# A change to a kernel

A Trainium2 kernel in raw Bass. Each change is traced through the code before it is run; then its result is given, and at the end why.

## The inputs

From the reference program:

~~~python
kernel_name = 'mk_perceiver_d1_seqx_r4_1ae3d5'
~~~

The reference program's inputs, by name, type and shape:

~~~text
x: float32 [2, 64, 256]
ctx_1024: float32 [2, 1024, 256]
L0_xattn_Wq: float32 [256, 1024]
L0_xattn_Wkv: float32 [256, 2048]
L0_xattn_null_key: float32 [64]
L0_xattn_null_value: float32 [64]
L0_xattn_Wout: float32 [1024, 256]
L0_xattn_bout: float32 [256]
L0_attn_Wq: float32 [256, 256]
L0_attn_Wk: float32 [256, 256]
L0_attn_Wv: float32 [256, 512]
L0_attn_Wg: float32 [256, 512]
L0_attn_Wgk1: float32 [256, 16]
L0_attn_Wgk2: float32 [16, 256]
L0_attn_bgk2: float32 [256]
L0_attn_Wo: float32 [512, 256]
L0_attn_g_norm_weight: float32 [128]
L0_ffn_wg: float32 [256, 8]
L0_ffn_fc1_w: float32 [8, 1024, 256]
L0_ffn_fc1_b: float32 [8, 1024]
L0_ffn_fc2_w: float32 [8, 1024, 256]
L0_ffn_fc2_b: float32 [8, 256]
L0_ffn_ln_gamma: float32 [256]
L0_ffn_ln_beta: float32 [256]
~~~

## The kernel

This version passes the check below. Parts that the changes do not touch are left out, as marked.

~~~python
from contextlib import ExitStack
import numpy as np
import concourse.bass as bass
from concourse import mybir
F32 = mybir.dt.float32
F32R = mybir.dt.float32r
U32 = mybir.dt.uint32
ALU = mybir.AluOpType
ACT = mybir.ActivationFunctionType
AX = mybir.AxisListType
P = 128
B, S, D = 2, 64, 256
NK = 1024
# ... lines 14 to 26 stand in the diff
GATE_NORM = 16.0
E, FH = 8, 1024
FC = FH // P
N_TOK = B * S
CAP = 2 * int(1.25 * ((N_TOK + E - 1) // E))
SLOTS = 64
# ... lines 33 to 39 stand in the diff
    t = np.arange(P)
    c[:, C_EYE:C_EYE + P] = np.eye(P)
# ... lines 42 to 49 stand in the diff
        cols = t[right]
        same = block[:, None] == block[None, cols]
        c[:, C_MASK + n * 64:C_MASK + (n + 1) * 64] = same & ~right[:, None]
        u, at = t[:, None], t[None, :]
        in_right = (u >= edge[None, :]) & (u <= at)
# ... lines 55 to 58 left out
def block_kernel(nc, a, out):
    with ExitStack() as whole:
        def sem(name):
            return whole.enter_context(nc.semaphore(name))
        def alloc(stack, name, shape, dt=F32):
            return stack.enter_context(nc.sbuf_tensor(name, shape, dt))
        ps = whole.enter_context(nc.psum_tensor("ps", [P, 8, 512], F32))
        def keep(name, shape, dt=F32):
            return alloc(whole, name, shape, dt)
        const = keep("const", [P, C_WIDTH])
        eye = const[:, C_EYE:C_EYE + P]
# ... lines 70 to 77 stand in the diff
        xn = keep("xn", [P, D])
        xnT = keep("xnT", [P, DC, P])
        bout = keep("bout", [P, D])
        gamma = keep("gamma", [P, D])
        beta = keep("beta", [P, D])
        gnorm = keep("gnorm", [P, LDV])
        stat = keep("stat", [P, 4, 16])
# ... lines 85 to 87 left out
        w_lg = keep("w_lg", [P, DC, LH * LDV])
        w_lo = keep("w_lo", [P, LH, D])
        w_gk1 = keep("w_gk1", [P, DC, LR])
        w_gk2 = keep("w_gk2", [32, LH * LDK])
        w_route = keep("w_route", [P, DC, E])
# ... lines 93 to 127 stand in the diff
        for e in range(E):
            w1.append(keep(f"w1_{e}", [P, DC, FH]))
            w2.append(keep(f"w2_{e}", [P, FC, D]))
        lin = ExitStack()
        lqT = alloc(lin, "lqT", [P, 2, 2, P])
        lkT = alloc(lin, "lkT", [P, 2, P])
        lowT = alloc(lin, "lowT", [32, P])
        gate = alloc(lin, "gate", [P, 4, LH * LDK])
        lv = alloc(lin, "lv", [P, LH * LDV])
# ... lines 137 to 143 stand in the diff
        lstat = alloc(lin, "lstat", [P, 4, LH])
        lin.close()
        moe = whole
        rt = alloc(moe, "rt", [P, 16, 8])
# ... lines 148 to 152 left out
        xd = alloc(moe, "xd", [P, DC, E * SLOTS])
        hid = alloc(moe, "hid", [P, FH])
        hu = alloc(moe, "hu", [P, FC, 2, CAP])
        ht = alloc(moe, "ht", [P, FC, 2, CAP])
        hT = alloc(moe, "hT", [P, 2, FC, 2, SLOTS])
# ... lines 158 to 167 stand in the diff
        ld_small = sem("ld_small")
        ld_exp = [sem(f"ld_exp{e}") for e in range(E)]
        st_out = sem("st_out")
        dve_seq = sem("dve_seq")
        act_seq = sem("act_seq")
        var_ready = sem("var_ready")
        rstd_ready = sem("rstd_ready")
        xn_ready = sem("xn_ready")
# ... lines 176 to 181 stand in the diff
        nk_tanh = sem("nk_tanh")
        null_psum = sem("null_psum")
        null_ready = sem("null_ready")
        wk_high = sem("wk_high")
        wk_ready = sem("wk_ready")
        ctxT_high = sem("ctxT_high")
# ... lines 188 to 193 stand in the diff
        el_ready = sem("el_ready")
# ... lines 195 to 205 stand in the diff
        low_ready = sem("low_ready")
        logit_psum = sem("logit_psum")
        qk_psum = sem("qk_psum")
        qk_ready = sem("qk_ready")
# ... lines 210 to 224 left out
        lr_ready = sem("lr_ready")
# ... lines 226 to 250 left out
        out_ready = sem("out_ready")
        units = [(b, c, g) for b in range(B) for c in range(NC) for g in range(G)]
        NU = len(units)
        STEPS = NU * KT
# ... lines 255 to 260 stand in the diff
            def load_chunk(n):
                b, c = n // NC, n % NC
# ... lines 263 to 286 stand in the diff
            sp.dma_start(gnorm[:], rows("gnorm")).then_inc(ld_small, 16)
            sp.dma_start(b1[:], a["b1"]).then_inc(ld_small, 16)
            for e in range(E):
                half = SLOTS * (e % 2)
                sp.dma_start(b2[half:half + SLOTS, e // 2, :],
                             a["b2"][e:e + 1, :].broadcast_to([SLOTS, D])).then_inc(ld_small, 16)
            sp.dma_start(w_v[:], a["Wkv"][:, INNER:2 * INNER].rearrange("(c p) n -> p c n", p=P)).then_inc(ld_wv, 16)
            sp.dma_start(w_out[:], chunked("Wout")).then_inc(ld_wv, 16)
            load_chunk(2)
            sp.dma_start(w_lq[:], chunked("lWq")).then_inc(ld_lin, 16)
            sp.dma_start(w_lk[:], chunked("lWk")).then_inc(ld_lin, 16)
            sp.dma_start(w_lv[:], chunked("lWv")).then_inc(ld_lin, 16)
            sp.dma_start(w_lg[:], chunked("lWg")).then_inc(ld_lin, 16)
            sp.dma_start(w_lo[:], chunked("lWo")).then_inc(ld_lin, 16)
# ... lines 301 to 315 stand in the diff
                    sp.wait_ge(wo_psum, 1)
                sp.dma_start(w1[e][:], a["fc1T"][e].rearrange("(c p) n -> p c n", p=P)).then_inc(ld_exp[e], 16)
                sp.dma_start(w2[e][:], a["fc2"][e].rearrange("(c p) n -> p c n", p=P)).then_inc(ld_exp[e], 16)
            sp.wait_ge(out_ready, 1)
            sp.dma_start(out, fin[:, 2, :]).then_inc(st_out, 16)
# ... lines 321 to 343 stand in the diff
            def link(ins):
                seq[0] += 1
                ins.then_inc(act_seq, 1)
                act.wait_ge(act_seq, seq[0])
# ... lines 348 to 377 stand in the diff
                if s >= NE:
                    act.wait_ge(esum_ready, s - NE + 1)
                    act.wait_ge(mix_done, s - NE + 1)
                nc.scalar.activation(ex[:, r], ps[:, S_BANK + s % 2], ACT.Exp, scale=DH ** -0.5)
                nc.scalar.activation(ex_h[:, r], ps[:, S_BANK + s % 2], ACT.Exp, scale=DH ** -0.5).then_inc(e_ready, 1)
                if s + KT < STEPS:
# ... lines 384 to 391 stand in the diff
            link(nc.scalar.activation(gate[:, 0], ps[:, 3, 0:D], ACT.Abs))
            link(nc.scalar.activation(gate[:, 1], gate[:, 0], ACT.Exp, scale=-1.0))
            nc.scalar.activation(gate[:, 2], gate[:, 1], ACT.Ln, bias=1.0).then_inc(gln_ready, 1)
# ... lines 395 to 397 left out
            for pair in range(2):
                act.wait_ge(dec_psum, pair + 1)
                bank = (6, 2)[pair]
                src = ps[:, bank:bank + 2, :].rearrange("p a n -> p (a n)")[:, 0:NL * P]
                nc.scalar.activation(decay[:, pair].rearrange("p l t -> p (l t)"), src, ACT.Exp,
                                     scale=1.0 / GATE_NORM).then_inc(dec_ready, 1)
            act.wait_ge(g_psum, 1)
            nc.scalar.activation(silu[:, 0], ps[:, 5], ACT.Tanh, scale=0.5).then_inc(gtanh_ready, 1)
# ... lines 406 to 412 left out
            nc.scalar.activation(rt[:, 2], rt[:, 1], ACT.Exp, accum_out=rt[:, 3, 0:1]).then_inc(rexp_ready, 1)
            act.wait_ge(xd_psum, 2)
            copy(xd[:, 1], ps[:, 5], xd_ready)
            for n in range(E // 2):
# ... lines 417 to 421 left out
                for half in range(2):
# ... lines 423 to 425 left out
                    nc.scalar.activation(ht[:, 4 * half:4 * half + 4], hu[:, 4 * half:4 * half + 4], ACT.Tanh,
                                         scale=0.5).then_inc(ht_ready, 1)
# ... lines 428 to 431 left out
        def _(dve):
            V = nc.vector
            seq = [0]
            def link(ins):
                seq[0] += 1
                ins.then_inc(dve_seq, 1)
                dve.wait_ge(dve_seq, seq[0])
            def norm_stats(n, src):
                link(V.bn_stats(stat[:, n, 0:6], src))
                link(V.bn_aggr(stat[:, n, 6:8], stat[:, n, 0:6]))
                V.tensor_scalar(stat[:, n, 8:9], stat[:, n, 7:8], LN_EPS, None, ALU.add).then_inc(var_ready, 1)
            def normalise(n, dst, src):
                dve.wait_ge(rstd_ready, n + 1)
                return V.tensor_scalar(dst, src, stat[:, n, 6:7], stat[:, n, 9:10], ALU.subtract, ALU.mult)
# ... lines 446 to 495 stand in the diff
                r = s % NE
                dve.wait_ge(e_ready, s + 1)
# ... lines 498 to 537 stand in the diff
            for r in range(2):
                rows = slice(64 * r, 64 * r + 64)
                V.tensor_scalar(lqT[rows, :, r, :], qk[rows, 0], LDK ** -0.5, None, ALU.mult).then_inc(qk_ready, 1)
            V.tensor_copy(lkT[:], qk[:, 1]).then_inc(qk_ready, 1)
# ... lines 542 to 545 left out
            for pair in range(2):
                dve.wait_ge(dec_ready, pair + 1)
                V.tensor_tensor(kx[:, pair], decay[:, pair],
                                lkT[:, pair].unsqueeze(1).broadcast_to([P, NL, P]), ALU.mult).then_inc(kx_ready, 1)
                for n, half in enumerate(LEVELS):
# ... lines 551 to 558 stand in the diff
            for n, half in enumerate(LEVELS):
                dve.wait_ge(lev_psum, 2 + n // 2)
                src = ps[:, (1, 6, 7)[n // 2], 256 * (n % 2):256 * (n % 2) + 256].rearrange("p (h m l) -> p h m l", h=LH, l=half)
                mask = const[:, C_MASK + 64 * n:C_MASK + 64 * n + 64].bitcast(U32).rearrange("p (m l) -> p m l", l=half)
                mask = mask.unsqueeze(1).broadcast_to([P, LH, 64 // half, half])
# ... lines 564 to 572 left out
            V.scalar_tensor_tensor(out=lo[:, 1].rearrange("p (h d) -> p h d", d=LDV),
                                   in0=silu[:, 1].rearrange("p (h d) -> p h d", d=LDV), scalar=0.5,
                                   in1=gnorm[:].unsqueeze(1).broadcast_to([P, LH, LDV]), op0=ALU.mult,
                                   op1=ALU.mult).then_inc(v_ready, 1)
            dve.wait_ge(sq_ready, 1)
            link(V.tensor_reduce(lstat[:, 0], lo[:, 0].rearrange("p (h d) -> p h d", d=LDV), AX.X, ALU.add))
            V.tensor_scalar(lstat[:, 1], lstat[:, 0], 1.0 / LDV, LN_EPS, ALU.mult, ALU.add).then_inc(ms_ready, 1)
            dve.wait_ge(lr_ready, 1)
# ... lines 581 to 584 left out
            V.tensor_tensor(lo[:, 0], lo[:, 2], lo[:, 1], ALU.mult).then_inc(lo_ready, 1)
# ... lines 586 to 589 left out
            V.tensor_tensor(x2[:], x2[:], beta[:], ALU.add).then_inc(x2_ready, 1)
# ... lines 591 to 611 left out
            V.scalar_tensor_tensor(out=onehot[:], in0=slot_no, scalar=slot[1], in1=onehot[:], op0=ALU.is_equal,
                                   op1=ALU.add).then_inc(oh_ready, 1)
# ... lines 614 to 619 left out
            link(V.tensor_scalar(rt[:, 13, 0:2], rt[:, 11, 0:2], rt[:, 12, 2:3], None, ALU.mult))
            dve.wait_ge(xd_psum, 1)
            V.tensor_copy(xd[:, 0], ps[:, 3]).then_inc(xd_ready, 1)
            dve.wait_ge(oh_ready, 1)
            link(V.tensor_scalar(gated[:], slot_no, slot[0], rt[:, 13, 0:1], ALU.is_equal, ALU.mult))
# ... lines 625 to 631 stand in the diff
                    dve.wait_ge(hidT_psum, 2 * n + half + 1)
                    if n >= 1:
                        dve.wait_ge(hT_ready, 2 * (n - 1) + half + 1)
                    bias = b1[:, 2 * n:2 * n + 2, chunks].rearrange("p e c -> p c e").unsqueeze(3)
                    V.tensor_tensor(hu[:, chunks],
                                    ps[:, 6 + half].rearrange("p (c e s) -> p c e s", c=4, e=2)[:, :, :, 0:CAP],
                                    bias.broadcast_to([P, 4, 2, CAP]), ALU.add).then_inc(hu_ready, 1)
                for half in range(2):
# ... lines 640 to 643 left out
                    V.scalar_tensor_tensor(out=hT[:, n % 2, chunks, :, 0:CAP], in0=ht[:, chunks], scalar=1.0,
                                           in1=hu[:, chunks], op0=ALU.add, op1=ALU.mult).then_inc(hT_ready, 1)
            def rows_out(n):
# ... lines 647 to 649 left out
                V.scalar_tensor_tensor(out=ysb[:, n % 2], in0=ps[:, 2, 0:D], scalar=0.5, in1=b2[:, n],
                                       op0=ALU.mult, op1=ALU.add).then_inc(y_ready, 1)
# ... lines 652 to 660 left out
            dve.wait_ge(c_psum, E // 2)
# ... lines 662 to 666 left out
            V.tensor_tensor(fin[:, 2], fin[:, 0], x2[:], ALU.add).then_inc(out_ready, 1)
        @block.tensor
        def _(pe):
            MM = nc.tensor.matmul
# ... lines 671 to 675 left out
            def split_product(dst, lhs, rhs, start, stop):
                parts = [(0, 0), (0, 1), (1, 0)]
                for m, (i, j) in enumerate(parts):
# ... lines 679 to 706 stand in the diff
                b, c, g = units[u]
                n = b * NC + c
                pe.wait_ge(el_ready, s + 1)
                pe.wait_ge(ctx_ready, n + 1)
                if b == 1 and c == 0 and t == 0:
                    pe.wait_ge(mixT_ready, DC * (g + 1))
                for half in range(DC):
                    cols = slice(half * P, (half + 1) * P)
                    last = split_product(ps[:, mix_bank(half, g)], [x[:, n % 2, t, cols] for x in (ctx_h, ctx_l)],
# ... lines 716 to 760 stand in the diff
                for c in range(DC):
                    last = MM(ps[:, 1 + j // 4, (j % 4) * P:(j % 4 + 1) * P], w_q[:, c, j * P:(j + 1) * P],
# ... lines 763 to 770 stand in the diff
                last = MM(ps[0:H, 3, 0:P], null_kt[:, j], qT[:, j], start=j == 0, stop=j == NPAIR - 1)
# ... lines 772 to 801 stand in the diff
            for w, weight in enumerate((w_lq, w_lk)):
                for j in range(2):
                    for c in range(DC):
                        last = MM(ps[:, 1, (2 * w + j) * P:(2 * w + j + 1) * P], weight[:, c, j * P:(j + 1) * P],
# ... lines 806 to 808 left out
            MM(ps[:, 3, 0:LH * LDK], lowT[0:LR + 1], w_gk2[0:LR + 1], start=True, stop=True).then_inc(logit_psum, 1)
# ... lines 810 to 816 left out
            for pair in range(2):
                bank = (6, 2)[pair]
                lhs = gate[:, 3, pair * P:(pair + 1) * P]
                MM(ps[:, bank], lhs, const[:, C_DECAY:C_DECAY + 512], start=True, stop=True)
# ... lines 821 to 837 stand in the diff
            pe.wait_ge(v_ready, 1)
            for h in range(LH):
                last = MM(ps[:, 2, h * LDV:(h + 1) * LDV], att[:, h], lv[:, h * LDV:(h + 1) * LDV], start=True,
# ... lines 841 to 856 left out
            MM(ps[:, 2, 0:2 * E], strict, pick[:].rearrange("p k e -> p (k e)"), start=True, stop=False,
               skip_group_check=True)
            MM(ps[:, 2, E:2 * E], ones, pick[:, 0], start=False, stop=True, skip_group_check=True).then_inc(loc_psum, 1)
            pe.wait_ge(oh_ready, 1)
            for c in range(DC):
                MM(ps[:, (3, 5)[c]], xn[:, c * P:(c + 1) * P], onehot[:], start=True, stop=True).then_inc(xd_psum, 1)
# ... lines 863 to 893 left out
            def combine(n):
# ... lines 895 to 897 left out
                MM(ps[:, 4, 0:D], gatedT[:, n], ysb[:, n % 2], start=n == 0, stop=n == E // 2 - 1).then_inc(c_psum, 1)
# ... lines 899 to 924 left out
def kernel(**inputs):
# ... lines 926 to 935 left out
    null_k = np.zeros((P, NPAIR, H), np.float32)
    null_v = np.zeros((H, INNER), np.float32)
    for h in range(H):
        rows = slice(DH * (h % 2), DH * (h % 2) + DH)
# ... lines 940 to 952 left out
~~~

## The check

Each version is built for the chip and then run in the instruction-level simulator with its race detector on. The run must end, and the outputs must be finite and agree with the reference within bounds. A version can fail by a data race, a semaphore race, a deadlock, NaN or inf, wrong values, a read of memory that it has not written, or a refusal by the build. The simulator fills memory that was never written with NaN and refuses most reads of bytes that still belong to an earlier tile.

## Change 1, to the kernel above

~~~diff
--- before.py
+++ after.py
@@ -14,13 +14,14 @@
 H, DH = 16, 64
 INNER = H * DH
 DC = D // P
-CK = 512
+CK = 256
 NC = NK // CK
 KT = CK // P
 G = 2
 HG = H // G
 PG = HG // 2
 NPAIR = H // 2
+PK = PG // KT
 LH, LDK, LDV, LR = 4, 64, 128, 16
 LEVELS = [32, 16, 8, 4, 2, 1]
 NL = len(LEVELS)
@@ -33,7 +34,7 @@
 LN_EPS = 1e-5
 GATE_EPS = 1.1920929e-07
 assert B * S == P and CAP <= SLOTS
-C_EYE, C_STRICT, C_ONES, C_IOTA8, C_ROWONE, C_MASK, C_DECAY, C_SLOT = 0, 128, 256, 384, 392, 400, 784, 1552
+C_EYE, C_ONES, C_STRICT, C_IOTA8, C_MASK, C_DECAY, C_SLOT = 0, 128, 256, 384, 392, 776, 1544
 C_WIDTH = C_SLOT + E * SLOTS
 def shape_constants():
     c = np.zeros((P, C_WIDTH), np.float32)
@@ -42,8 +43,6 @@
     c[:, C_STRICT:C_STRICT + P] = t[:, None] < t[None, :]
     c[:, C_ONES:C_ONES + P] = 1.0
     c[:, C_IOTA8:C_IOTA8 + E] = np.arange(E)
-    c[:, C_ROWONE] = LN_EPS
-    c[:, C_ROWONE + 1] = -0.5
     for n, half in enumerate(LEVELS):
         block, right = t // (2 * half), t // half % 2 == 1
         edge = block * 2 * half + half
@@ -70,8 +69,8 @@
         strict = const[:, C_STRICT:C_STRICT + P]
         ones = const[:, C_ONES:C_ONES + P]
         iota8 = const[:, C_IOTA8:C_IOTA8 + E]
-        minus_half = const[:, C_ROWONE + 1:C_ROWONE + 2]
         slot_no = const[:, C_SLOT:C_SLOT + E * SLOTS]
+        minus_half = keep("minus_half", [P, LH])
         x0 = keep("x0", [P, D])
         x1 = keep("x1", [P, D])
         x2 = keep("x2", [P, D])
@@ -93,35 +92,38 @@
         b1 = keep("b1", [P, E, FC])
         b2 = keep("b2", [P, E // 2, D])
         attn_a = ExitStack()
+        w_k_stage = alloc(attn_a, "w_k_stage", [P, G, DC, INNER // G])
+        stage_t = alloc(attn_a, "stage_t", [P, 2, DC, CK])
+        stage_n = alloc(attn_a, "stage_n", [P, 2, KT, D])
+        w_k_h = alloc(attn_a, "w_k_h", [P, G, DC, INNER // G], F32R)
+        w_k_l = alloc(attn_a, "w_k_l", [P, G, DC, INNER // G], F32R)
         ctxT_h = alloc(attn_a, "ctxT_h", [P, 2, DC, CK], F32R)
         ctxT_l = alloc(attn_a, "ctxT_l", [P, 2, DC, CK], F32R)
-        w_k_h = alloc(attn_a, "w_k_h", [P, DC, INNER], F32R)
-        w_k_l = alloc(attn_a, "w_k_l", [P, DC, INNER], F32R)
-        stage_t = alloc(attn_a, "stage_t", [P, 2, DC, CK])
-        stage_n = alloc(attn_a, "stage_n", [P, 2, KT, D])
-        keys = alloc(attn_a, "keys", [P, 2 * PG, CK])
+        keys = alloc(attn_a, "keys", [P, 2, PK, CK])
+        keys_h = alloc(attn_a, "keys_h", [P, 2, PG, CK], F32R)
+        keys_l = alloc(attn_a, "keys_l", [P, 2, PG, CK], F32R)
         ctx_h = alloc(attn_a, "ctx_h", [P, 2, KT, D], F32R)
         ctx_l = alloc(attn_a, "ctx_l", [P, 2, KT, D], F32R)
         NE = 4
-        ex = alloc(attn_a, "ex", [P, NE, CK])
-        ex_h = alloc(attn_a, "ex_h", [P, NE, CK], F32R)
-        ex_l = alloc(attn_a, "ex_l", [P, NE, CK], F32R)
-        q_blk = alloc(attn_a, "q_blk", [P, NPAIR, B, P])
+        ex = alloc(attn_a, "ex", [P, NE, 512])
+        ex_h = alloc(attn_a, "ex_h", [P, NE, 512], F32R)
+        ex_l = alloc(attn_a, "ex_l", [P, NE, 512], F32R)
+        q_h = alloc(attn_a, "q_h", [P, NPAIR, B, P], F32R)
+        q_l = alloc(attn_a, "q_l", [P, NPAIR, B, P], F32R)
+        alloc(attn_a, "unused", [P, 1024])
         attn_b = ExitStack()
         w_v = alloc(attn_b, "w_v", [P, DC, INNER])
         w_out = alloc(attn_b, "w_out", [P, FC, D])
         mixT = alloc(attn_b, "mixT", [P, DC, H, B, S])
         ex_sum = alloc(attn_b, "ex_sum", [P, H, B, S])
         w_q = mixT[:, 0].rearrange("p h b s -> p (h b s)").rearrange("p (c n) -> p c n", c=DC)
-        null_v = alloc(attn_b, "null_v", [H, INNER])
+        null_v = alloc(attn_b, "null_v", [P, INNER])
         null_k = alloc(attn_b, "null_k", [P, NPAIR, H])
         null_kt = alloc(attn_b, "null_kt", [P, NPAIR, H])
-        null_ex = alloc(attn_b, "null_ex", [H, P])
+        null_ex = alloc(attn_b, "null_ex", [P, P])
         qT = alloc(attn_b, "qT", [P, NPAIR, P])
-        mixed = alloc(attn_b, "mixed", [P, INNER])
         mixedT = alloc(attn_b, "mixedT", [P, FC, P])
-        den = alloc(attn_b, "den", [P, H])
-        w_k_stage = keys[:, 2 * PG - 4:2 * PG, :].rearrange("p (g c) n -> p g c n", g=G)
+        share = alloc(attn_b, "share", [P, G, PG, P])
         attn_b.close()
         attn_a.close()
         w1, w2 = [], []
@@ -137,7 +139,7 @@
         silu = alloc(lin, "silu", [P, 2, LH * LDV])
         decay = alloc(lin, "decay", [P, 2, NL, P])
         kx = alloc(lin, "kx", [P, 2, NL, P])
-        qx = alloc(lin, "qx", [P, 2, 2, NL, 64])
+        qx = alloc(lin, "qx", [P, 2, NL, 2, 64])
         att = alloc(lin, "att", [P, LH, P])
         lo = alloc(lin, "lo", [P, 3, LH * LDV])
         loT = alloc(lin, "loT", [P, LH, P])
@@ -158,10 +160,15 @@
         ysb = alloc(moe, "ysb", [P, 2, D])
         fin = alloc(moe, "fin", [P, 3, D])
         ld_x = sem("ld_x")
+        ld_eye = sem("ld_eye")
         ld_const = sem("ld_const")
+        ld_row = sem("ld_row")
+        half_ready = sem("half_ready")
+        q_high = sem("q_high")
         ld_wq = sem("ld_wq")
-        ld_wk = [sem(f"ld_wk{g}") for g in range(G)]
+        ld_wk = [[sem(f"ld_wk{g}{d}") for d in range(DC)] for g in range(G)]
         ld_ctx = [sem(f"ld_ctx{n}") for n in range(B * NC)]
+        ld_ctxT = [sem(f"ld_ctxT{n}") for n in range(B * NC)]
         ld_null = sem("ld_null")
         ld_wv = sem("ld_wv")
         ld_lin = sem("ld_lin")
@@ -176,6 +183,7 @@
         xnT_psum = sem("xnT_psum")
         xnT_ready = sem("xnT_ready")
         zero_ready = sem("zero_ready")
+        zero_ql = sem("zero_ql")
         q_psum = sem("q_psum")
         q_tanh = sem("q_tanh")
         q_ready = sem("q_ready")
@@ -188,6 +196,7 @@
         ctxT_ready = sem("ctxT_ready")
         ctx_ready = sem("ctx_ready")
         k_psum = sem("k_psum")
+        k_tanh = sem("k_tanh")
         k_ready = sem("k_ready")
         s_psum = sem("s_psum")
         e_ready = sem("e_ready")
@@ -195,11 +204,10 @@
         esum_ready = sem("esum_ready")
         mix_done = sem("mix_done")
         mixT_ready = sem("mixT_ready")
+        mixT_half = sem("mixT_half")
         den_psum = sem("den_psum")
         o_psum = sem("o_psum")
         o_ready = sem("o_ready")
-        oT_psum = sem("oT_psum")
-        oT_ready = sem("oT_ready")
         wo_psum = sem("wo_psum")
         x1_ready = sem("x1_ready")
         low_psum = sem("low_psum")
@@ -255,6 +263,10 @@
         def mix_bank(half, g):
             return 2 * half + g
         K_BANK, S_BANK = 4, 6
+        def den_bank(g):
+            return (4, 6)[g]
+        def value_bank(g):
+            return (5, 7)[g]
         block = whole.enter_context(nc.Block())
         @block.sync
         def _(sp):
@@ -263,24 +275,29 @@
                 if n >= 2:
                     sp.wait_ge(ctx_ready, n - 1)
                 cols = slice(b * NK + c * CK, b * NK + (c + 1) * CK)
-                sp.dma_start(stage_t[:, n % 2], a["ctxT"][:, cols].rearrange("(c p) n -> p c n", p=P)).then_inc(ld_ctx[n], 16)
-                sp.dma_start(stage_n[:, n % 2], a["ctx"][cols, :].rearrange("(t p) d -> p t d", p=P)).then_inc(ld_ctx[n], 16)
+                sp.dma_start(stage_t[:, n % 2], a["ctxT"][:, cols].rearrange("(c p) n -> p c n", p=P)).then_inc(ld_ctxT[n], 16)
+                if n:
+                    sp.dma_start(stage_n[:, n % 2], a["ctx"][cols, :].rearrange("(t p) d -> p t d", p=P)).then_inc(ld_ctx[n], 16)
             def load_wk(g):
-                sp.dma_start(w_k_stage[:, g],
-                             a["Wkv"][:, g * 512:(g + 1) * 512].rearrange("(c p) n -> p c n", p=P)).then_inc(ld_wk[g], 16)
+                for d in range(DC):
+                    sp.dma_start(w_k_stage[:, g, d],
+                                 a["Wkv"][d * P:(d + 1) * P, g * 512:(g + 1) * 512]).then_inc(ld_wk[g][d], 16)
             def chunked(name, p=P):
                 return a[name].rearrange("(c p) n -> p c n", p=p)
             def rows(name, n=P):
                 return a[name].rearrange("(o d) -> o d", o=1).broadcast_to([n, a[name].shape[0]])
             sp.dma_start(x0[:], a["x"]).then_inc(ld_x, 16)
+            sp.dma_start(const[:, 0:C_STRICT], a["const"][:, 0:C_STRICT]).then_inc(ld_eye, 16)
+            load_chunk(0)
             load_wk(0)
-            sp.dma_start(const[:], a["const"]).then_inc(ld_const, 16)
-            load_chunk(0)
             sp.dma_start(w_q, chunked("Wq")).then_inc(ld_wq, 16)
+            sp.dma_start(null_k[:], a["null_k"]).then_inc(ld_null, 16)
+            sp.dma_start(stage_n[:, 0], a["ctx"][0:CK, :].rearrange("(t p) d -> p t d", p=P)).then_inc(ld_ctx[0], 16)
             load_wk(1)
-            sp.dma_start(null_v[:], a["null_v"]).then_inc(ld_null, 16)
-            sp.dma_start(null_k[:], a["null_k"]).then_inc(ld_null, 16)
             load_chunk(1)
+            sp.wait_ge(zero_ready, 3)
+            sp.dma_start(null_v[0:H], a["null_v"]).then_inc(ld_null, 16)
+            sp.dma_start(const[:, C_STRICT:], a["const"][:, C_STRICT:]).then_inc(ld_const, 16)
             sp.dma_start(bout[:], rows("bout")).then_inc(ld_small, 16)
             sp.dma_start(gamma[:], rows("gamma")).then_inc(ld_small, 16)
             sp.dma_start(beta[:], rows("beta")).then_inc(ld_small, 16)
@@ -301,15 +318,14 @@
             sp.dma_start(w_gk1[:], chunked("Wgk1")).then_inc(ld_lin, 16)
             sp.dma_start(w_gk2[0:LR + 1], a["Wgk2b"]).then_inc(ld_lin, 16)
             sp.dma_start(w_route[:], chunked("wg")).then_inc(ld_lin, 16)
-            load_chunk(3)
+            for n in range(3, B * NC):
+                load_chunk(n)
             for e in range(E):
                 if e == 0:
+                    sp.wait_ge(ctx_ready, B * NC)
+                if e == 1:
                     sp.wait_ge(k_psum, STEPS)
                 if e == 2:
-                    sp.wait_ge(ctx_ready, B * NC)
-                if e == 3:
-                    sp.wait_ge(s_psum, STEPS)
-                if e == 4:
                     sp.wait_ge(mix_done, STEPS)
                     sp.wait_ge(esum_ready, STEPS)
                 if e == 7:
@@ -321,23 +337,26 @@
             sp.wait_ge(st_out, 16)
         @block.gpsimd
         def _(pool):
-            nc.gpsimd.memset(q_blk[:], 0.0).then_inc(zero_ready, 1)
-            pool.wait_ge(ld_const, 16)
+            nc.gpsimd.memset(minus_half[:], -0.5).then_inc(half_ready, 1)
+            pool.wait_ge(half_ready, 1)
             for n in range(3):
                 pool.wait_ge(var_ready, n + 1)
-                nc.gpsimd.tensor_tensor(stat[:, n, 9:10], stat[:, n, 8:9], minus_half, ALU.pow).then_inc(rstd_ready, 1)
+                nc.gpsimd.tensor_tensor(stat[:, n, 9:10], stat[:, n, 8:9], minus_half[:, 0:1], ALU.pow).then_inc(rstd_ready, 1)
                 if n == 0:
+                    nc.gpsimd.memset(q_h[:].bitcast(F32), 0.0).then_inc(zero_ready, 1)
+                    nc.gpsimd.memset(null_ex[:], 0.0).then_inc(zero_ready, 1)
+                    nc.gpsimd.memset(null_v[:], 0.0).then_inc(zero_ready, 1)
+                    nc.gpsimd.memset(ex_sum[:], 0.0).then_inc(zero_ready, 1)
                     pool.wait_ge(wo_psum, 1)
                     nc.gpsimd.memset(lowT[:], 1.0).then_inc(zero_ready, 1)
                     nc.gpsimd.memset(lqT[:], 0.0).then_inc(zero_ready, 1)
                 if n == 1:
                     pool.wait_ge(ms_ready, 1)
-                    nc.gpsimd.tensor_tensor(lstat[:, 2], lstat[:, 1], minus_half.broadcast_to([P, LH]),
-                                            ALU.pow).then_inc(lr_ready, 1)
+                    nc.gpsimd.tensor_tensor(lstat[:, 2], lstat[:, 1], minus_half[:], ALU.pow).then_inc(lr_ready, 1)
                     pool.wait_ge(lw_psum, 1)
                     nc.gpsimd.memset(hT[:], 0.0).then_inc(zero_ready, 1)
             pool.wait_ge(var_ready, 4)
-            nc.gpsimd.tensor_tensor(stat[:, 3, 9:10], stat[:, 3, 8:9], minus_half, ALU.pow).then_inc(rstd_ready, 1)
+            nc.gpsimd.tensor_tensor(stat[:, 3, 9:10], stat[:, 3, 8:9], minus_half[:, 0:1], ALU.pow).then_inc(rstd_ready, 1)
         @block.scalar
         def _(act):
             seq = [0]
@@ -348,30 +367,43 @@
             def copy(dst, src, done):
                 nc.scalar.activation(dst, src, ACT.Copy).then_inc(done, 1)
             def split_wk(g):
-                act.wait_ge(ld_wk[g], 16)
-                copy(w_k_h[:, :, g * 512:(g + 1) * 512], w_k_stage[:, g], wk_high)
+                for d in range(DC):
+                    act.wait_ge(ld_wk[g][d], 16)
+                    copy(w_k_h[:, g, d], w_k_stage[:, g, d], wk_high)
             def keys_tanh(kp):
-                u = kp // PG
+                u, i = divmod(kp, KT)
                 act.wait_ge(k_psum, kp + 1)
-                if kp == PG:
-                    act.wait_ge(wk_ready, G)
+                if kp >= 2:
+                    act.wait_ge(k_ready, kp - 1)
                 if u >= 2:
                     act.wait_ge(s_psum, KT * (u - 1))
-                nc.scalar.activation(keys[:, kp % (2 * PG)], ps[:, K_BANK + kp % 2], ACT.Tanh).then_inc(k_ready, 1)
+                src = ps[:, K_BANK + kp % 2].rearrange("p (j n) -> p j n", j=PK)
+                nc.scalar.activation(keys[:, kp % 2], src, ACT.Tanh)
+                nc.scalar.activation(keys_h[:, u % 2, PK * i:PK * (i + 1)], src, ACT.Tanh).then_inc(k_tanh, 1)
+            act.wait_ge(ld_ctxT[0], 16)
+            copy(ctxT_h[:, 0], stage_t[:, 0], ctxT_high)
             split_wk(0)
-            act.wait_ge(ld_ctx[0], 32)
-            copy(ctxT_h[:, 0], stage_t[:, 0], ctxT_high)
-            split_wk(1)
-            act.wait_ge(ld_null, 32)
+            act.wait_ge(ld_null, 16)
             nc.scalar.activation(null_kt[:], null_k[:], ACT.Tanh).then_inc(nk_tanh, 1)
+            keys_tanh(0)
             for j in range(2):
                 act.wait_ge(q_psum, j + 1)
-                nc.scalar.activation(qT[:, 4 * j:4 * j + 4], ps[:, 1 + j].rearrange("p (j t) -> p j t", t=P),
-                                     ACT.Tanh).then_inc(q_tanh, 1)
-                for kp in range(2 * j, 2 * j + 2):
-                    keys_tanh(kp)
+                src = ps[:, 1 + j].rearrange("p (j t) -> p j t", t=P)
+                nc.scalar.activation(qT[:, 4 * j:4 * j + 4], src, ACT.Tanh).then_inc(q_tanh, 1)
+                if j == 0:
+                    act.wait_ge(zero_ready, 1)
+                for r in range(2):
+                    rows = slice(64 * r, 64 * r + 64)
+                    nc.scalar.activation(q_h[rows, 4 * j:4 * j + 4, :, S * r:S * r + S],
+                                         src[rows].rearrange("p j (b q) -> p j b q", b=B), ACT.Tanh).then_inc(q_high, 1)
+            split_wk(1)
+            keys_tanh(1)
+            act.wait_ge(zero_ready, 2)
             act.wait_ge(null_psum, 1)
-            nc.scalar.activation(null_ex[:], ps[0:H, 3, 0:P], ACT.Exp, scale=DH ** -0.5).then_inc(null_ready, 1)
+            nc.scalar.activation(null_ex[0:H], ps[0:H, 3, 0:P], ACT.Exp, scale=DH ** -0.5).then_inc(null_ready, 1)
+            act.wait_ge(null_ready, 1)
+            act.wait_ge(zero_ready, 4)
+            act.dma_start(ex_sum[0:1].rearrange("o h b q -> o h (b q)"), null_ex[0:H].unsqueeze(0)).then_inc(ld_row, 16)
             for s in range(STEPS):
                 act.wait_ge(s_psum, s + 1)
                 r = s % NE
@@ -384,8 +416,9 @@
                     keys_tanh(s + KT)
             act.preload_act_table_set("natural_log_exp_and_others")
             for g in range(G):
-                act.wait_ge(oT_psum, g + 1)
-                copy(mixedT[:, 4 * g:4 * g + 4], ps[:, 0].rearrange("p (c t) -> p c t", t=P), oT_ready)
+                act.wait_ge(mix_done, STEPS - (G - 1 - g) * KT)
+                copy(mixT[:, 1, HG * g:HG * (g + 1), B - 1, :],
+                     ps[:, mix_bank(1, g)].rearrange("p (h q) -> p h q", q=S), mixT_half)
             act.wait_ge(xnT_psum, 2)
             copy(xnT[:], ps[:, 0, 0:DC * P].rearrange("p (c t) -> p c t", c=DC), xnT_ready)
             act.wait_ge(logit_psum, 1)
@@ -446,50 +479,60 @@
             def low_part(dst, full, high):
                 return V.tensor_tensor(dst, full, high.bitcast(F32), ALU.subtract)
             def split_wk(g):
-                dve.wait_ge(wk_high, g + 1)
-                cols = slice(g * 512, (g + 1) * 512)
-                low_part(w_k_l[:, :, cols], w_k_stage[:, g], w_k_h[:, :, cols]).then_inc(wk_ready, 1)
+                for d in range(DC):
+                    dve.wait_ge(wk_high, DC * g + d + 1)
+                    low_part(w_k_l[:, g, d], w_k_stage[:, g, d], w_k_h[:, g, d]).then_inc(wk_ready, 1)
             def split_ctxT(n):
                 r = n % 2
                 if n == 0:
                     dve.wait_ge(ctxT_high, 1)
                 else:
-                    dve.wait_ge(ld_ctx[n], 32)
+                    dve.wait_ge(ld_ctxT[n], 16)
                     if n >= 2:
-                        dve.wait_ge(k_psum, G * PG * (n - 1))
+                        dve.wait_ge(k_psum, G * KT * (n - 1))
                     link(V.tensor_copy(ctxT_h[:, r], stage_t[:, r]))
                 low_part(ctxT_l[:, r], stage_t[:, r], ctxT_h[:, r]).then_inc(ctxT_ready, 1)
             def split_ctx(n):
                 r = n % 2
-                dve.wait_ge(ld_ctx[n], 32)
+                dve.wait_ge(ld_ctx[n], 16)
                 if n >= 2:
                     dve.wait_ge(mix_done, G * KT * (n - 1))
                 link(V.tensor_copy(ctx_h[:, r], stage_n[:, r]))
                 low_part(ctx_l[:, r], stage_n[:, r], ctx_h[:, r]).then_inc(ctx_ready, 1)
-            def evacuate(u):
+            def split_keys(kp):
+                u, i = divmod(kp, KT)
+                dve.wait_ge(k_tanh, kp + 1)
+                if u >= 2:
+                    dve.wait_ge(s_psum, KT * (u - 1))
+                pairs = slice(PK * i, PK * (i + 1))
+                low_part(keys_l[:, u % 2, pairs], keys[:, kp % 2], keys_h[:, u % 2, pairs]).then_inc(k_ready, 1)
+            def evacuate(u, halves=DC):
                 b, c, g = units[u]
                 dve.wait_ge(mix_done, KT * (u + 1))
-                for half in range(DC):
+                for half in range(halves):
                     V.tensor_copy(mixT[:, half, HG * g:HG * (g + 1), b, :],
                                   ps[:, mix_bank(half, g)].rearrange("p (h q) -> p h q", q=S)).then_inc(mixT_ready, 1)
+            V.memset(q_l[:].bitcast(F32), 0.0).then_inc(zero_ql, 1)
             dve.wait_ge(ld_x, 16)
             norm_stats(0, x0[:])
             normalise(0, xn[:], x0[:]).then_inc(xn_ready, 1)
+            split_ctxT(0)
             split_wk(0)
-            split_ctxT(0)
             dve.wait_ge(xnT_psum, 1)
             V.tensor_copy(xnT[:], ps[:, 0, 0:DC * P].rearrange("p (c t) -> p c t", c=DC)).then_inc(xnT_ready, 1)
-            split_wk(1)
+            split_keys(0)
+            dve.wait_ge(zero_ql, 1)
             for j in range(2):
-                dve.wait_ge(q_tanh, j + 1)
-                dve.wait_ge(zero_ready, 1)
                 for r in range(2):
-                    V.tensor_copy(q_blk[64 * r:64 * r + 64, 4 * j:4 * j + 4, :, S * r:S * r + S],
-                                  qT[64 * r:64 * r + 64, 4 * j:4 * j + 4].rearrange("p j (b q) -> p j b q", b=B)
-                                  ).then_inc(q_ready, 1)
+                    rows, cols = slice(64 * r, 64 * r + 64), slice(S * r, S * r + S)
+                    dve.wait_ge(q_high, 2 * j + r + 1)
+                    low_part(q_l[rows, 4 * j:4 * j + 4, :, cols],
+                             qT[rows, 4 * j:4 * j + 4].rearrange("p j (b q) -> p j b q", b=B),
+                             q_h[rows, 4 * j:4 * j + 4, :, cols]).then_inc(q_ready, 1)
+                if j == 0:
+                    split_wk(1)
+            split_keys(1)
             split_ctx(0)
-            dve.wait_ge(ld_small, 16 * (5 + E))
-            V.tensor_tensor(x1[:], x0[:], bout[:], ALU.add).then_inc(x1_ready, 1)
             for s in range(STEPS):
                 u, t = divmod(s, KT)
                 b, c, g = units[u]
@@ -498,40 +541,42 @@
                 if s >= NE:
                     dve.wait_ge(mix_done, s - NE + 1)
                 low_part(ex_l[:, r], ex[:, r], ex_h[:, r]).then_inc(el_ready, 1)
+                if s + KT < STEPS:
+                    split_keys(s + KT)
                 total = ex_sum[:, HG * g:HG * (g + 1), b, :]
                 tile = ex[:, r].rearrange("p (h q) -> p h q", q=S)
-                if c == 0 and t == 0:
-                    V.tensor_copy(total, tile).then_inc(esum_ready, 1)
+                if s == 0:
+                    dve.wait_ge(ld_row, 16)
                 else:
                     dve.wait_ge(esum_ready, s)
-                    V.tensor_tensor(total, total, tile, ALU.add).then_inc(esum_ready, 1)
+                V.tensor_tensor(total, total, tile, ALU.add).then_inc(esum_ready, 1)
                 n = b * NC + c
-                if g == 0 and n + 1 < B * NC:
-                    if t == 1:
+                if t == 0 and n + 1 < B * NC:
+                    if g == 0:
                         split_ctxT(n + 1)
-                if g == 1 and n + 1 < B * NC and t == 2:
-                    split_ctx(n + 1)
-                if t == 2 and u >= 1 and units[u - 1][1] == NC - 1:
-                    evacuate(u - 1)
+                    else:
+                        split_ctx(n + 1)
+                if t == 0 and u >= 2 and units[u - 2][1] == NC - 1:
+                    evacuate(u - 2)
             def finish_group(g):
                 dve.wait_ge(den_psum, g + 1)
-                cols = slice(HG * g, HG * (g + 1))
-                bank = (5, 6)[g]
-                link(V.reciprocal(den[:, cols], ps[:, bank, 0:HG]))
+                link(V.reciprocal(share[:, g], ps[:, den_bank(g)].rearrange("p (j t) -> p j t", t=P)))
                 dve.wait_ge(o_psum, g + 1)
-                V.tensor_tensor(mixed[:, 512 * g:512 * (g + 1)].rearrange("p (h d) -> p h d", d=DH),
-                                ps[:, K_BANK + g].rearrange("p (h d) -> p h d", d=DH),
-                                den[:, cols].unsqueeze(2).broadcast_to([P, HG, DH]), ALU.mult).then_inc(o_ready, 1)
+                V.tensor_tensor(mixedT[:, PG * g:PG * (g + 1)], ps[:, value_bank(g)].rearrange("p (j t) -> p j t", t=P),
+                                share[:, g], ALU.mult).then_inc(o_ready, 1)
+            evacuate(NU - 2, 1)
             finish_group(0)
-            evacuate(NU - 1)
+            evacuate(NU - 1, 1)
+            dve.wait_ge(ld_small, 16 * (5 + E))
+            V.tensor_tensor(x1[:], x0[:], bout[:], ALU.add).then_inc(x1_ready, 1)
             finish_group(1)
             dve.wait_ge(wo_psum, 1)
             dve.wait_ge(x1_ready, 1)
-            link(V.tensor_tensor(x1[:], x1[:], ps[:, 1, 0:D], ALU.add))
+            link(V.tensor_tensor(x1[:], x1[:], ps[:, 2, 0:D], ALU.add))
             norm_stats(1, x1[:])
             normalise(1, xn[:], x1[:]).then_inc(xn_ready, 1)
             dve.wait_ge(low_psum, 1)
-            dve.wait_ge(zero_ready, 3)
+            dve.wait_ge(zero_ready, 6)
             V.tensor_copy(lowT[0:LR], ps[0:LR, 2, 0:P]).then_inc(low_ready, 1)
             dve.wait_ge(qk_psum, 1)
             qk = ps[:, 1].rearrange("p (w j t) -> p w j t", w=2, j=2)
@@ -551,8 +596,9 @@
                     right = lqT[:, pair].rearrange("p r (m w l) -> p r m w l", w=2, l=half)[:, :, :, 1, :]
                     dec = decay[:, pair, n].rearrange("p (m w l) -> p m w l", w=2, l=half)[:, :, 1, :]
                     dec = dec.unsqueeze(1).broadcast_to([P, 2, 64 // half, half])
-                    V.tensor_tensor(qx[:, pair, :, n].rearrange("p r (m l) -> p r m l", l=half), right, dec,
+                    V.tensor_tensor(qx[:, pair, n].rearrange("p r (m l) -> p r m l", l=half), right, dec,
                                     ALU.mult).then_inc(qx_ready, 1)
+            dve.wait_ge(ld_const, 16)
             dve.wait_ge(lev_psum, 1)
             link(V.tensor_tensor(att[:], ps[:, 0].rearrange("p (h t) -> p h t", t=P),
                                  eye.unsqueeze(1).broadcast_to([P, LH, P]), ALU.mult))
@@ -625,7 +671,7 @@
             dve.wait_ge(xd_psum, 2)
             link(V.tensor_scalar(onehot[:], slot_no, slot[1], rt[:, 13, 1:2], ALU.is_equal, ALU.mult))
             V.tensor_tensor(gated[:], gated[:], onehot[:], ALU.add).then_inc(gated_ready, 1)
-            dve.wait_ge(zero_ready, 4)
+            dve.wait_ge(zero_ready, 7)
             def bias_and_silu(n):
                 for half in range(2):
                     chunks = slice(4 * half, 4 * half + 4)
@@ -679,28 +725,30 @@
                     last = MM(dst, lhs[i], rhs[j], start=start and m == 0, stop=stop and m == len(parts) - 1)
                 return last
             def project_keys(kp):
-                u, j = divmod(kp, PG)
+                u, i = divmod(kp, KT)
                 b, c, g = units[u]
                 n = b * NC + c
                 pe.wait_ge(ctxT_ready, n + 1)
-                pe.wait_ge(wk_ready, g + 1)
+                pe.wait_ge(wk_ready, DC * (g + 1))
                 if kp >= 2:
-                    pe.wait_ge(k_ready, kp - 1)
-                cols = slice((g * PG + j) * P, (g * PG + j + 1) * P)
-                for d in range(DC):
-                    last = split_product(ps[:, K_BANK + kp % 2], [w[:, d, cols] for w in (w_k_h, w_k_l)],
-                                         [x[:, n % 2, d, :] for x in (ctxT_h, ctxT_l)], d == 0, d == DC - 1)
+                    pe.wait_ge(k_tanh, kp - 1)
+                for j in range(PK):
+                    cols = slice((PK * i + j) * P, (PK * i + j + 1) * P)
+                    for d in range(DC):
+                        last = split_product(ps[:, K_BANK + kp % 2, j * CK:(j + 1) * CK],
+                                             [w[:, g, d, cols] for w in (w_k_h, w_k_l)],
+                                             [x[:, n % 2, d, :] for x in (ctxT_h, ctxT_l)], d == 0, d == DC - 1)
                 last.then_inc(k_psum, 1)
             def scores(s):
                 u, t = divmod(s, KT)
                 b, c, g = units[u]
-                pe.wait_ge(k_ready, PG * (u + 1))
+                pe.wait_ge(k_ready, KT * (u + 1))
                 if s >= 2:
                     pe.wait_ge(e_ready, s - 1)
                 for j in range(PG):
-                    last = MM(ps[:, S_BANK + s % 2, j * P:(j + 1) * P],
-                              keys[:, PG * (u % 2) + j, t * P:(t + 1) * P], q_blk[:, g * PG + j, b, :],
-                              start=True, stop=True)
+                    last = split_product(ps[:, S_BANK + s % 2, j * P:(j + 1) * P],
+                                         [k[:, u % 2, j, t * P:(t + 1) * P] for k in (keys_h, keys_l)],
+                                         [q[:, g * PG + j, b, :] for q in (q_h, q_l)], True, True)
                 last.then_inc(s_psum, 1)
             def weighted_sum(s):
                 u, t = divmod(s, KT)
@@ -716,45 +764,40 @@
                                          [x[:, s % NE, :] for x in (ex_h, ex_l)], c == 0 and t == 0,
                                          c == NC - 1 and t == KT - 1)
                 last.then_inc(mix_done, 1)
-            def denominators(g, bank):
+            def denominators(g):
                 pe.wait_ge(esum_ready, STEPS - (G - 1 - g) * KT)
-                heads = range(HG * g, HG * (g + 1))
-                MM(ps[:, bank, 0:HG], null_ex[:], eye[0:H, HG * g:HG * (g + 1)], start=True, stop=False,
-                   skip_group_check=True)
-                for n, h in enumerate(heads):
-                    last = MM(ps[:, bank, n:n + 1], ex_sum[:, h].rearrange("p b q -> p (b q)"), ones[:, 0:1],
-                              start=False, stop=n == HG - 1, skip_group_check=True)
+                for j in range(PG):
+                    for r in range(2):
+                        h = HG * g + 2 * j + r
+                        last = MM(ps[64 * r:64 * r + 64, den_bank(g), j * P:(j + 1) * P], ones[:, 0:DH],
+                                  ex_sum[:, h].rearrange("p b q -> p (b q)"), start=True, stop=True)
                 last.then_inc(den_psum, 1)
             def null_values(g):
-                MM(ps[:, K_BANK + g], null_ex[:], null_v[:, 512 * g:512 * (g + 1)], start=True, stop=False,
-                   skip_group_check=True)
+                for j in range(PG):
+                    MM(ps[:, value_bank(g), j * P:(j + 1) * P], null_v[:, (PG * g + j) * P:(PG * g + j + 1) * P],
+                       null_ex[:], start=j == 0, stop=False, skip_group_check=True)
             def values(g):
-                pe.wait_ge(mixT_ready, DC * (G + g + 1))
+                pe.wait_ge(mixT_ready, 2 * DC + g + 1)
+                pe.wait_ge(mixT_half, g + 1)
                 pe.wait_ge(ld_wv, 32)
-                for n, h in enumerate(range(HG * g, HG * (g + 1))):
+                for j in range(PG):
                     for half in range(DC):
-                        last = MM(ps[:, K_BANK + g, n * DH:(n + 1) * DH],
-                                  mixT[:, half, h].rearrange("p b q -> p (b q)"), w_v[:, half, h * DH:(h + 1) * DH],
-                                  start=False, stop=n == HG - 1 and half == DC - 1, skip_group_check=True)
+                        for r in range(2):
+                            h = HG * g + 2 * j + r
+                            last = MM(ps[64 * r:64 * r + 64, value_bank(g), j * P:(j + 1) * P],
+                                      w_v[:, half, h * DH:(h + 1) * DH],
+                                      mixT[:, half, h].rearrange("p b q -> p (b q)"), start=False,
+                                      stop=j == PG - 1 and half == DC - 1, skip_group_check=True)
                 last.then_inc(o_psum, 1)
-            def transpose_mixed(g):
+            def output(g):
                 pe.wait_ge(o_ready, g + 1)
-                if g:
-                    pe.wait_ge(oT_ready, g)
-                for n in range(4):
-                    last = nc.tensor.transpose(ps[:, 0, n * P:(n + 1) * P],
-                                               mixed[:, 512 * g + n * P:512 * g + (n + 1) * P], eye)
-                last.then_inc(oT_psum, 1)
-            def output(g):
-                pe.wait_ge(oT_ready, g + 1)
                 for n in range(4 * g, 4 * g + 4):
-                    last = MM(ps[:, 1, 0:D], mixedT[:, n], w_out[:, n], start=n == 0, stop=n == FC - 1)
+                    last = MM(ps[:, 2, 0:D], mixedT[:, n], w_out[:, n], start=n == 0, stop=n == FC - 1)
                 if g == G - 1:
                     last.then_inc(wo_psum, 1)
-            pe.wait_ge(ld_const, 16)
+            pe.wait_ge(ld_eye, 16)
             transpose_xn(0)
             project_keys(0)
-            project_keys(1)
             pe.wait_ge(xnT_ready, 1)
             pe.wait_ge(ld_wq, 16)
             for j in range(NPAIR):
@@ -763,8 +806,7 @@
                               xnT[:, c], start=c == 0, stop=c == DC - 1)
                 if j % 4 == 3:
                     last.then_inc(q_psum, 1)
-            project_keys(2)
-            project_keys(3)
+            project_keys(1)
             pe.wait_ge(q_tanh, 2)
             pe.wait_ge(nk_tanh, 1)
             for j in range(NPAIR):
@@ -772,30 +814,31 @@
             last.then_inc(null_psum, 1)
             pe.wait_ge(q_ready, 4)
             LAG = 2
-            for s in range(STEPS + LAG):
+            for s in range(STEPS):
                 if s == LAG:
                     pe.wait_ge(null_ready, 1)
-                if s < STEPS:
-                    scores(s)
-                    if s + KT < STEPS:
-                        project_keys(s + KT)
+                scores(s)
+                if s + KT < STEPS:
+                    project_keys(s + KT)
                 if s >= LAG:
                     weighted_sum(s - LAG)
             pe.wait_ge(k_ready, STEPS)
-            denominators(0, 5)
+            denominators(0)
+            pe.wait_ge(ld_null, 32)
             null_values(0)
+            weighted_sum(STEPS - 2)
             values(0)
-            transpose_mixed(0)
-            pe.wait_ge(o_ready, 1)
-            denominators(1, 6)
+            weighted_sum(STEPS - 1)
+            pe.wait_ge(e_ready, STEPS)
+            denominators(1)
             null_values(1)
+            output(0)
             values(1)
-            output(0)
-            transpose_mixed(1)
             output(1)
             transpose_xn(1)
             pe.wait_ge(xnT_ready, 2)
             pe.wait_ge(ld_lin, 16 * 8)
+            pe.wait_ge(ld_const, 16)
             for c in range(DC):
                 last = MM(ps[0:LR, 2, 0:P], w_gk1[:, c], xnT[:, c], start=c == 0, stop=c == DC - 1)
             last.then_inc(low_psum, 1)
@@ -821,17 +864,17 @@
                 MM(ps[:, bank + 1, 0:NL * P - 512], lhs, const[:, C_DECAY + 512:C_DECAY + NL * P], start=True,
                    stop=True).then_inc(dec_psum, 1)
             pe.wait_ge(qk_ready, 3)
-            for h in range(LH):
-                last = MM(ps[:, 0, h * P:(h + 1) * P], lkT[:, h // 2], lqT[:, h // 2, h % 2], start=True, stop=True)
+            for pair in range(2):
+                last = MM(ps[:, 0, 2 * pair * P:2 * (pair + 1) * P], lkT[:, pair], lqT[:, pair], start=True, stop=True)
             last.then_inc(lev_psum, 1)
             pe.wait_ge(kx_ready, 2)
             pe.wait_ge(dec_ready, 2)
             for n in range(NL):
                 pe.wait_ge(qx_ready, NL + n + 1)
-                for h in range(LH):
-                    at = 256 * (n % 2) + 64 * h
-                    last = MM(ps[:, (1, 6, 7)[n // 2], at:at + 64], kx[:, h // 2, n], qx[:, h // 2, h % 2, n],
-                              start=True, stop=True)
+                for pair in range(2):
+                    at = 256 * (n % 2) + 128 * pair
+                    last = MM(ps[:, (1, 6, 7)[n // 2], at:at + 128], kx[:, pair, n], qx[:, pair, n], start=True,
+                              stop=True)
                 if n % 2:
                     last.then_inc(lev_psum, 1)
             pe.wait_ge(att_ready, 1)
~~~

### Trace

1. The diff in order.
 - Constants: CK 512→256, so NC=4, KT=2, PK=2, NU=16, STEPS=32. The const columns are reordered and `minus_half` becomes its own tile.
 - SBUF: attn_a is re-laid with `keys`, `keys_h`, `keys_l`, `q_h`, `q_l` and a pad. In attn_b, `null_v` and `null_ex` grow to P rows, `share` is added, and `mixed` and `den` go. `qx` is permuted.
 - Semaphores: `ld_eye`, `ld_row`, `half_ready`, `q_high`, `ld_wk[g][d]`, `ld_ctxT`, `zero_ql`, `k_tanh` and `mixT_half` are new. The oT pair is removed.
 - SP: loads are reordered, `null_v` moves behind `zero_ready` 3, and the expert gates change.
 - Pool: new memsets. ACT: keys are written twice, q_h is made, and a row DMA is added. DVE: `split_keys`, a new evacuation schedule, `share`.
 - PE: split scores, transposed denominators and values in banks 4 to 7, output in bank 2, paired level matmuls.

2. Space. attn_a is 8+4+4+8+8+4+4+4+8+8+4+4+8+8+8+8+8+4 = 112 KiB, the same as before. attn_b was 58,944 bytes and is now 58,880. `minus_half` adds 16 bytes and const loses 32. The total does not grow.

3. Expert overlays are 16 KiB each.
 - e0 covers w_k_stage, stage_t and stage_n, and waits for `ctx_ready` 8.
 - e1 covers w_k_h and w_k_l, and waits for `k_psum` 32.
 - e2 to e6 cover 32–112 KiB (ctxT through the pad), after `mix_done` 32 and `esum_ready` 32.
 - e7 covers w_v and w_out, after `wo_psum`.
 Every last reader precedes its gate.

4. Key pipeline. Can `keys_tanh(kp)` overwrite `keys[:, kp % 2]` early? `act.wait_ge(k_ready, kp - 1)` means split_keys(kp-2) is done. For keys_h with u=2, `s_psum` 2 means unit 0 is scored. PE reuses bank 4+kp%2 after `k_tanh` kp-1, which sits on the second of two ACT reads in ACT's strict FIFO. At s=0, scores(0) needs `k_ready` 2 and project_keys(2) needs `k_tanh` 1 and `wk_ready` 4. At s=16, project_keys(18) needs `ctxT_ready` 5, given at DVE step 12. The last trip, s=31, projects nothing. No cycle appears.

5. Startup order. DVE's split_keys(0) needs ACT's keys_tanh(0). Its split_wk(1), after j=0, needs ACT to pass q j=1, whose `q_psum` comes behind project_keys(0) on PE and otherwise waits for xnT and w_q. PE's project_keys(1) needs `wk_ready` 2. This proceeds. The q_h zeros come before the ACT writes through `zero_ready` 1, and the q_l zeros through `zero_ql`.

6. Evacuation. Unit 6 is evacuated at step 16 (mix_done 14) and unit 7 at step 18, giving `mixT_ready` 4. weighted_sum(16) runs at PE iteration 18, needs 2, and gets it. The tail adds 5 and 6, which values(g) awaits as `2 * DC + g + 1`. ACT copies banks 2 and 3 at mix_done 30 and 32, while weighted_sum(30) and (31) write banks 1 and 3. Bank 3 is read only after 32.

7. Tail banks. Denominators(0) and null_values(0) use banks 4 and 5 after `k_ready` 32. Group 1 uses 6 and 7 after `e_ready` 32. output writes bank 2 after o_ready 1, which follows values(0) and so `mixT_half` 1. In bank 5 the first null matmul clears the bits of all four quadrants, later j overwrite, and values accumulate onto set bits.

8. Zero rows. Pool's counts are q_h 1, null_ex 2, null_v 3, ex_sum 4, lowT 5, lqT 6, hT 7. The waits of 1, 2, 3, 4, 6 and 7 match. ex_sum row 0 is filled by DMA after `zero_ready` 4 and awaited through `ld_row` 16 at s=0.

9. That DMA reads `null_ex[0:H].unsqueeze(0)`, a pattern with a size-1 leading dim and partitions in dim 1. The Trainium skill warns, on its DMA page, that an SBUF-side pattern stepping partitions in a later dim mis-addresses on the chip. Whether the unit dim is dropped before lowering does not show in the printed lines, so this stays a risk of wrong values.

10. DMA semaphores by count. `ld_ctxT[n]` and `ld_ctx[n]` carry one DMA each and are awaited at 16. `ld_wk[g][d]`, `ld_eye`, `ld_row` and `ld_const` likewise. `ld_wv` is awaited at 32 and `ld_small` at 16*(5+E), both full totals. `ld_null` carries two: null_k, then `sp.dma_start(null_v[0:H], a["null_v"]).then_inc(ld_null, 16)`. ACT now has `act.wait_ge(ld_null, 16)` before reading null_k, where it used to wait for 32.

11. Can null_v's increments meet that 16? Only if null_v can be issued before null_k has landed. Between the two on SP stand stage_n, load_wk(1), load_chunk(1) with n=1 (no wait inside) and `sp.wait_ge(zero_ready, 3)`. That third memset follows `var_ready` 1 and `half_ready`, so it depends on `ld_x` and DVE statistics, never on null_k. No wait on `ld_null` precedes the null_v issue. Both DMAs can therefore be in flight on one semaphore. The skill's DMA page says completion is not FIFO per issuing engine, and that a wait below the full sum can be filled by the later DMA's engine completions. So the value 16 does not identify null_k, and the Tanh on null_k is not ordered behind its load.

12. PE's `pe.wait_ge(ld_null, 32)` is the full total and sound, but it comes much later and cannot help ACT.

13. Remaining places. Const columns 0–255 (eye, ones) are covered by `ld_eye`. Masks, decay and slot are covered by the `ld_const` waits on PE and DVE. The qx pair order matches column 64*h in the level banks. The F32R zeros are written through an F32 bitcast, and no printed rule forbids it.

14. Weighing. Buffers, banks and counts otherwise close. The `ld_null` wait at 16 with two unordered DMAs is an ambiguity in the program's ordering itself, present whatever the actual timing, and is met early, before step 0. The row DMA's pattern is the second risk. The forecast is a semaphore race on `ld_null`.

Verdict before the run: it fails with a semaphore race (chance of passing: 27 in 100).

### Result

The version was refused by the build.

~~~text
ValueError: I-189: neuron-cc cannot compile the DMA traced at kernel.py:406. Its source access pattern on null_ex is [[1, 1], [128, 16], [1, 128]] ([step, count] in elements, after Bass reshaped it to match the other side), starting at element 0. Dim 0 has a step of 1, but dim 0 on SB visits partitions, which are 128 elements apart in this tensor. To stay inside one partition, make that partition dim 0 with a count of 1 and put the steps in later dims, for example tile[p : p + 1, :].rearrange("o (a b) -> o a b", b=...). To visit several partitions, step a multiple of 128 elements, or issue one DMA for each step of dim 0.
  line 994, in kernel: r = _run(nc, [feed], core_ids=[0])
~~~

## Trying a fix

Step 9 found it: `null_ex[0:H].unsqueeze(0)` gives dim 0 the refused [1, 1], with the 16 partitions in dim 1. A repair needs one DMA per head, partition first on both sides. Step 11's `ld_null` overlap, hidden behind the refusal, is mended by a separate semaphore.

~~~diff
--- before.py
+++ after.py
@@ -171,4 +171,5 @@
         ld_ctxT = [sem(f"ld_ctxT{n}") for n in range(B * NC)]
         ld_null = sem("ld_null")
+        ld_null_v = sem("ld_null_v")
         ld_wv = sem("ld_wv")
         ld_lin = sem("ld_lin")
@@ -297,5 +298,5 @@
             load_chunk(1)
             sp.wait_ge(zero_ready, 3)
-            sp.dma_start(null_v[0:H], a["null_v"]).then_inc(ld_null, 16)
+            sp.dma_start(null_v[0:H], a["null_v"]).then_inc(ld_null_v, 16)
             sp.dma_start(const[:, C_STRICT:], a["const"][:, C_STRICT:]).then_inc(ld_const, 16)
             sp.dma_start(bout[:], rows("bout")).then_inc(ld_small, 16)
@@ -404,5 +405,6 @@
             act.wait_ge(null_ready, 1)
             act.wait_ge(zero_ready, 4)
-            act.dma_start(ex_sum[0:1].rearrange("o h b q -> o h (b q)"), null_ex[0:H].unsqueeze(0)).then_inc(ld_row, 16)
+            for h in range(H):
+                act.dma_start(ex_sum[0:1, h].rearrange("o b q -> o (b q)"), null_ex[h:h + 1]).then_inc(ld_row, 16)
             for s in range(STEPS):
                 act.wait_ge(s_psum, s + 1)
@@ -547,5 +549,5 @@
                 tile = ex[:, r].rearrange("p (h q) -> p h q", q=S)
                 if s == 0:
-                    dve.wait_ge(ld_row, 16)
+                    dve.wait_ge(ld_row, 16 * H)
                 else:
                     dve.wait_ge(esum_ready, s)
@@ -825,5 +827,5 @@
             pe.wait_ge(k_ready, STEPS)
             denominators(0)
-            pe.wait_ge(ld_null, 32)
+            pe.wait_ge(ld_null_v, 16)
             null_values(0)
             weighted_sum(STEPS - 2)
~~~

Each head's DMA moves 128 elements from one partition of `null_ex` to partition 0 of `ex_sum`, so dim 0 has count 1 on both sides. The 16 DMAs raise `ld_row` to 256, and DVE awaits that full total before its first addition. `null_k` and `null_v` no longer share a count. SBUF does not grow. The main risk is another fault that the refusal concealed, since the rest of the large change has not yet been simulated. Chance of passing: 70 in 100.

The patched version passed the check.

The run confirms that the pattern was the fault the build refused and that the patch cures it. The patched version was not run on a chip. "A repair needs one DMA per head" is too strong: the null term could also enter by a matmul in `denominators`, as before the change. The patch gives up the single transfer for 16. The separate `ld_null_v` was not tested alone, so the run does not prove that the overlap would have been reported.

## Why change 1 failed

The rule that decides comes from the message: dim 0 on SB visits partitions, so its step must be whole partitions. The Trainium skill's DMA page gives the same principle, that the partition comes from dim 0 only. It says, though, that such patterns build except the plain transposed form; here the build refuses one.

Before the change no DMA gathered these partitions. `denominators` took the null term by a matmul of `null_ex` with `eye`, partitions in dim 0.

On a chip. The build refuses this version, so no program exists and nothing reaches a chip.

The trace in hindsight. Step 9 reached the right line and the right rule, then left it as "a risk of wrong values" because "Whether the unit dim is dropped before lowering does not show". A refusal by the build was never considered.

Step 8 had already counted row 0 as "filled by DMA" without testing the operand. Step 14 then ranked a possible race above an illegal operand, which a build meets before any wait is simulated.

Steps 10 and 11 hold on the code: ACT waits for `ld_null` 16 while null_v's DMA, on the same semaphore, is ordered neither after that wait nor after null_k's increments. Whether the checker would report it was not run, since the patched version had already separated the two.

The sums of step 2 and the counts of steps 4, 6 and 8 recount correctly.

To carry over. When a new DMA folds several SBUF partitions into one row, write out both patterns as [step, count] and check that dim 0 on each SBUF side steps whole partitions and that the later dims stay inside one partition; an `unsqueeze(0)` before the partition dim fails this. Rank such an operand fault ahead of any race.
